# A change to a kernel

A Trainium2 kernel in raw Bass. Each change is traced through the code before it is run; then its result is given, and at the end why.

## The inputs

From the reference program:

~~~python
kernel_name = 'mk_vit_tower_d1_tok_img1024_r4_a5115e'
~~~

The reference program's inputs, by name, type and shape:

~~~text
x: float32 [64, 3, 96, 96]
L0_tok_W: float32 [256, 768]
L0_tok_b: float32 [256]
L0_attn_wq: float32 [256, 256]
L0_attn_bq: float32 [256]
L0_attn_wk: float32 [256, 256]
L0_attn_bk: float32 [256]
L0_attn_wv: float32 [256, 256]
L0_attn_bv: float32 [256]
L0_attn_wo: float32 [256, 256]
L0_attn_bo: float32 [256]
L0_attn_gamma: float32 [256]
L0_attn_beta: float32 [256]
L0_ffn_gate_w: float32 [256, 8]
L0_ffn_w1: float32 [8, 256, 1024]
L0_ffn_w2: float32 [8, 1024, 256]
~~~

## The kernel

This version passes the check below. Parts that the changes do not touch are left out, as marked.

~~~python
from contextlib import ExitStack
import numpy as np
import concourse.bass as bass
from concourse import mybir
F32 = mybir.dt.float32
F32R = mybir.dt.float32r
PARTS = ((0, 0), (0, 1), (1, 0))
ALU = mybir.AluOpType
ACT = mybir.ActivationFunctionType
AX = mybir.AxisListType.X
P = 128
B, C, IMG, PATCH = 64, 3, 96, 16
G = IMG // PATCH
N = G * G
D = 256
KD = D // P
KF = C * PATCH * PATCH // P
HEADS, HD = 16, 16
# ... lines 19 to 21 left out
UB = 6
UT = UB * N
NU = -(-B // UB)
LASTB = B - (NU - 1) * UB
TT = 3 * N
T = NU * UT
# ... lines 28 to 43 left out
def shape_masks():
# ... lines 45 to 52 left out
    m[:, M_M8:M_M8 + AB] = np.arange(P)[:, None] // HD == np.arange(AB)[None, :]
# ... lines 54 to 57 left out
        body(i, i, 1)
    pairs = (units - 4) // 2
    with eng.Fori(0, pairs) as p:
        body(p * 2 + 2, 0, p + 2)
        body(p * 2 + 3, 1, p + 2)
    for i in range(2 * pairs + 2, units):
        body(i, i % 2, i // 2 + 1)
def last_unit(i):
    return isinstance(i, int) and i == NU - 1
def build(nc, x, tok_w, tok_b, wq, bq, wk, bk, wv, bv, wo, bo, gamma, beta, gate_w, w1, w2, masks, out):
    def dram(name, shape):
        return nc.dram_tensor(name, shape, F32).ap()
    q_d = dram("q_scratch", [NU * UB, D, N])
    k_d = dram("k_scratch", [NU * UB, D, N])
    v_d = dram("v_scratch", [T, D])
    c_d = dram("c_scratch", [T, D])
    spt_d = dram("spt_scratch", [NU * 2, TT, 2 * TT])
    q_store, k_store = (t.rearrange("b (h p) t -> h p b t", p=P) for t in (q_d, k_d))
    q_load, k_load = (t.rearrange("b (d j) t -> (b d) (j t)", d=HD) for t in (q_d, k_d))
    c_view = c_d[0:B * N, :].rearrange("t e -> (t e)").rearrange("(b m h q d) -> h q (b m) d", b=B, h=2, q=N, d=HD)
    v_flat = v_d.rearrange("t e -> (t e)")
    top = ExitStack()
    with top:
        def sem(name):
            return top.enter_context(nc.semaphore(name))
        def sb(ctx, name, shape):
            return ctx.enter_context(nc.sbuf_tensor(name, shape, F32))
        def sbr(ctx, name, shape):
            return ctx.enter_context(nc.sbuf_tensor(name, shape, F32R))
        def parts(ctx, name, shape):
            return [sbr(ctx, name + "_hi", shape), sbr(ctx, name + "_lo", shape)]
        def psum(ctx, name):
            return ctx.enter_context(nc.psum_tensor(name, [P, 512], F32))
# ... lines 91 to 98 stand in the diff
        hb = sb(top, "hb", [TT, 2 * NU, D])
        x1b = sb(top, "x1b", [TT, 2 * NU, D])
        s_const = sem("const_in")
# ... lines 102 to 108 stand in the diff
        WTS = 14
        s_x = [sem("x_in0"), sem("x_in1")]
        s_wTt, s_wTc = sem("wT_transposed"), sem("wT_copied")
        s_hve = sem("h_var_eps")
# ... lines 113 to 119 stand in the diff
        s_qk, s_qkc, s_v, s_vc = sem("qk_done"), sem("qk_copied"), sem("v_done"), sem("v_copied")
        s_qkst, s_vst = sem("qk_stored"), sem("v_stored")
        s_wTl, s_pTl, s_x1Tl = sem("wT_low"), sem("patches_low"), sem("x1T_low")
        s_bq4, s_wp = sem("bq_scaled"), sem("weights_permuted")
        cs = [sb(top, f"cs{k}", [P, AB, AI, HD]) for k in range(2)]
        cN = [sb(top, f"cN{k}", [TT, 2, D]) for k in range(2)]
        s_c_in = [sem("ctx_in0"), sem("ctx_in1")]
        stage = ExitStack()
        qs = sb(stage, "qs", [P, KD, UT])
        ks = sb(stage, "ks", [P, KD, UT])
        vs = sb(stage, "vs", [TT, 2, D])
        qst = [sb(stage, f"qst{k}", [P, HEADS, N]) for k in range(2)]
        kst = [sb(stage, f"kst{k}", [P, HEADS, N]) for k in range(2)]
        vb = [sb(stage, f"vb{k}", [TT, 3, HEADS, 3, HD + 1]) for k in range(2)]
        Qc = [sb(stage, f"Qc{k}", [P, HEADS * N]) for k in range(2)]
        Kbd0 = sb(stage, "Kbd0", [P, HEADS, AB, N])
        Kc = sb(stage, "Kc", [P, HEADS * N])
        SC, PT, PV = bank[0:4], bank[6:8], bank[4:6]
        s_q_in = [sem("qk_in0"), sem("qk_in1")]
        s_v_in = [sem("v_in0"), sem("v_in1")]
        s_z, s_one, s_zb, s_pad = sem("values_zeroed"), sem("value_ones"), sem("banks_zeroed"), sem("padding_zeroed")
        s_Qc, s_Kc, s_Kbd = sem("Q_ordered"), sem("K_ordered"), sem("K_blocked")
        s_S, s_red, s_sub, s_exp = sem("scores_done"), sem("max_done"), sem("max_subtracted"), sem("exp_done")
        s_T, s_Tc, s_PV, s_rc, s_ctx = sem("probs_turned"), sem("probsT_copied"), sem("PV_done"), sem("rec_done"), sem("ctx_done")
        s_cst = [sem("ctx_stored0"), sem("ctx_stored1")]
        def load_qk(sp, i, par):
            for dst, src in ((qst, q_load), (kst, k_load)):
                sp.dma_start(dst[par][:].rearrange("p j t -> p (j t)"), src[bass.ds(i * P, P), :]).then_inc(s_q_in[par], 16)
        def load_v(sp, i, par):
            for s in range(AB):
                t0 = (i * AB + s) * N
                src = v_flat[bass.ds(t0 * D, N * D)].rearrange("(g k d) -> k g d", k=N, d=HD)
                r0 = s % 3 * N
                sp.dma_start(vb[par][r0:r0 + N, s // 3, :, s % 3, 0:HD], src).then_inc(s_v_in[par], 16)
# ... lines 154 to 161 left out
                                  qst[par][:].rearrange("p j t -> p t j")).then_inc(s_Qc, 1)
        def block_keys(Kbd, quarters=range(4)):
            mask = mk[:, M_M8:M_M8 + AB].unsqueeze(1).unsqueeze(3).to_broadcast([P, 4, AB, N])
            kg = Kc[:].rearrange("p (g k) -> p g k", k=N)
            for q in quarters:
                nc.gpsimd.tensor_tensor(Kbd[:, 4 * q:4 * q + 4], mask,
                                        kg[:, 4 * q:4 * q + 4, :].unsqueeze(2).to_broadcast([P, 4, AB, N]),
                                        ALU.mult).then_inc(s_Kbd, 1)
        def load_contexts(sp, i, par):
            src = c_d[bass.ds(i * UT, UT), :].rearrange("(u t) e -> t u e", u=2)
            sp.dma_start(cN[par][:], src).then_inc(s_c_in[par], 16)
        def store_projected(sp, j):
            sp.wait_ge(s_vc, j + 1)
            sp.wait_ge(s_qkc, j * 4 + 4)
            part_waits(sp)
            sp.dma_start(v_d[bass.ds(j * UT, UT), :].rearrange("(u t) e -> t u e", u=2), vs[:]).then_inc(s_vst, 16)
            for dst, src in ((q_store, qs), (k_store, ks)):
                for h in range(KD):
                    sp.dma_start(dst[h][:, bass.ds(j * UB, UB), :],
                                 src[:, h, :].rearrange("p (b t) -> p b t", t=N)).then_inc(s_qkst, 16)
        def store_contexts(sp, i, par):
            sp.wait_ge(s_ctx, (i + 1) * AI)
            part_waits(sp)
            for h in range(2):
                sp.dma_start(c_view[h][:, bass.ds(i * AB * AI, AB * AI), :],
                             cs[par][64 * h:64 * h + N].rearrange("p s m d -> p (s m) d")).then_inc(s_cst[par], 16)
        with ExitStack() as ctx, nc.allow_non_contiguous_dma(reason="bias columns"):
            XP = C * UB * G
            xraw = [sb(ctx, f"xraw{k}", [XP, PATCH * IMG]) for k in range(2)]
            xr = sb(ctx, "xr", [XP, G, PATCH * PATCH])
            wnat = sb(ctx, "wnat", [P, KD, C * PATCH * PATCH])
            wT = parts(ctx, "wT", [P, KF, D])
# ... lines 194 to 200 stand in the diff
            mv = sb(ctx, "mv", [TT, 2, 2])
            rs = sb(ctx, "rs", [TT, 2])
            ve = sb(ctx, "ve", [TT, 2])
            def patch_block(q, gg):
# ... lines 205 to 211 stand in the diff
                    def load_x(i, par):
                        nb = LASTB if isinstance(i, int) and i == NU - 1 else UB
                        for c in range(C):
                            src = x[bass.ds(i * UB, nb), c, :, :].rearrange("b (g r) w -> b g (r w)", g=G)
                            sp.dma_start(xraw[par][c * UB * G:c * UB * G + nb * G, :], src).then_inc(s_x[par], 16)
                    sp.dma_start(wnat[:], tok_w.rearrange("(h p) f -> p h f", p=P)).then_inc(s_const, 16)
# ... lines 218 to 229 stand in the diff
                    def body(i, par, uses):
                        sp.wait_ge(s_xr, i + 1)
                        if not (isinstance(i, int) and i >= NU - 2):
                            load_x(i + 2, par)
                        if not (isinstance(i, int) and i == 0):
                            store_projected(sp, i - 1)
                        if isinstance(i, int) and i >= NU - 2:
                            k = i - (NU - 2)
                            sp.wait_ge(s_qkst, 64 * 3)
                            sp.wait_ge(s_vst, 16 * 3)
                            sp.wait_ge(s_one, 2)
                            load_qk(sp, k, k)
                            load_v(sp, k, k)
                    over_units(sp, body)
                @block.gpsimd
                def _(pool):
                    nc.gpsimd.memset(nh[:], -0.5).then_inc(s_nh, 1)
                    for k in range(2):
                        nc.gpsimd.memset(vb[k][:], 0.0).then_inc(s_z, 1)
                    pool.wait_ge(s_nh, 1)
                    pool.wait_ge(s_wts, WTS * 16)
# ... lines 251 to 256 stand in the diff
                    pool.wait_ge(s_Kc, 1)
                    block_keys(Kbd0, (0, 1))
                @block.tensor
                def _(pe):
                    pe.wait_ge(s_const, 32)
                    for k in range(KF):
                        for h in range(KD):
                            last = nc.tensor.transpose(bank[k // 2][:, (k % 2) * D + h * P:(k % 2) * D + (h + 1) * P],
                                                       wnat[:, h, k * P:(k + 1) * P], ident)
                    last.then_inc(s_wTt, 1)
                    pe.wait_ge(s_wTl, 3)
                    def patches(i, par, uses):
                        pe.wait_ge(s_xr, i + 1)
                        pe.wait_ge(s_pTl, i * 3)
                        part_waits(pe)
                        for q in range(3):
                            for n in range(4):
                                last = nc.tensor.transpose(bank[q][:, n * XP:(n + 1) * XP],
                                                           xr[:, 2 * q + n // 2, n % 2 * P:(n % 2 + 1) * P], ident[0:XP, 0:XP])
                            last.then_inc(s_pT, 1)
                    def turn_normed(j):
                        pe.wait_ge(s_x1, j + 1)
                        pe.wait_ge(s_vc, j)
                        for h in range(KD):
                            for u in range(2):
                                last = nc.tensor.transpose(x1T_ps[:, h * UT + u * TT:h * UT + (u + 1) * TT],
                                                           x1s[:, u, h * P:(h + 1) * P], ident[0:TT, 0:TT])
                        last.then_inc(s_x1T, 1)
                    def project(j):
                        if isinstance(j, int) and j == 0:
                            pe.wait_ge(s_wp, 6 * KD)
                        pe.wait_ge(s_x1Tl, j + 1)
                        for u in range(2):
                            for k in range(KD):
                                for a, b in PARTS:
                                    last = nc.tensor.matmul(v_ps[0:TT, u * D:(u + 1) * D], x1Ts[a][:, k, u * TT:(u + 1) * TT],
                                                            wv_p[b][:, k, :], start=(k == 0 and (a, b) == PARTS[0]),
                                                            stop=(k == KD - 1 and (a, b) == PARTS[-1]))
                        last.then_inc(s_v, 1)
                        pe.wait_ge(s_qkc, j * 4)
                        for w, ps in ((wq_p, q_ps), (wk_p, k_ps)):
                            for h in range(KD):
                                for k in range(KD):
                                    for a, b in PARTS:
                                        last = nc.tensor.matmul(ps[:, h * UT:(h + 1) * UT], w[a][:, k, h * P:(h + 1) * P],
                                                                x1Ts[b][:, k, :], start=(k == 0 and (a, b) == PARTS[0]),
                                                                stop=(k == KD - 1 and (a, b) == PARTS[-1]))
                            last.then_inc(s_qk, 1)
# ... lines 305 to 329 stand in the diff
                    pe.wait_ge(s_wts, WTS * 16)
                    over_units(pe, body)
                    turn_normed(NU - 1)
                    project(NU - 1)
                @block.scalar
                def _(act):
                    act.wait_ge(s_wTt, 1)
                    for k in range(3):
                        nc.scalar.activation(wT[0][:, 2 * k:2 * k + 2, :], bank[k][:].rearrange("p (k n) -> p k n", k=2),
                                             ACT.Copy).then_inc(s_wTc, 1)
                    def patches(i):
                        for k in range(3):
                            act.wait_ge(s_pT, i * 3 + k + 1)
                            for gg in range(2):
                                src, dst = patch_block(k, gg)
                                last = nc.scalar.activation(dst[0], src, ACT.Copy)
                            last.then_inc(s_pTc, 1)
                    def copy_normed(j):
                        act.wait_ge(s_x1T, j + 1)
                        nc.scalar.activation(x1Ts[0][:], x1T_ps[:, 0:2 * UT].rearrange("p (k t) -> p k t", k=2),
                                             ACT.Copy).then_inc(s_x1Tc, 1)
                    def queries_keys(j):
                        act.wait_ge(s_qkst, j * 64)
                        for n, (dst, ps, scale) in enumerate(((qs, q_ps, HD ** -0.5), (ks, k_ps, 1.0))):
# ... lines 354 to 366 stand in the diff
                            patches(i + 1)
                        if lag:
                            queries_keys(i - 1)
                    patches(0)
                    act.wait_ge(s_wts, WTS * 16)
                    act.wait_ge(s_bq4, 1)
                    over_units(act, body)
                    copy_normed(NU - 1)
                    queries_keys(NU - 1)
                @block.vector
                def _(dve):
                    def regroup(i, par, uses):
                        dve.wait_ge(s_x[par], uses * 16 * C)
                        dve.wait_ge(s_pT, i * 3)
                        nc.vector.tensor_copy(xr[:].rearrange("p g (r w) -> p g r w", w=PATCH),
                                              xraw[par][:].rearrange("p (r g w) -> p g r w", g=G, w=PATCH)).then_inc(s_xr, 1)
                    def low_patches(i):
                        for k in range(3):
                            dve.wait_ge(s_pTc, i * 3 + k + 1)
                            for gg in range(2):
                                src, dst = patch_block(k, gg)
                                last = nc.vector.tensor_tensor(dst[1], src, dst[0], ALU.subtract)
                            last.then_inc(s_pTl, 1)
                    def low_normed(j):
                        dve.wait_ge(s_x1Tc, j + 1)
                        nc.vector.tensor_tensor(x1Ts[1][:], x1T_ps[:, 0:2 * UT].rearrange("p (k t) -> p k t", k=2),
                                                x1Ts[0][:], ALU.subtract).then_inc(s_x1Tl, 1)
                    regroup(0, 0, 1)
                    for k in range(3):
                        dve.wait_ge(s_wTc, k + 1)
                        nc.vector.tensor_tensor(wT[1][:, 2 * k:2 * k + 2, :], bank[k][:].rearrange("p (k n) -> p k n", k=2),
# ... lines 398 to 404 stand in the diff
                                  src[:, k].rearrange("p (j d) -> p d j", d=HD)) for dst, src in ((wq_p, wq_s), (wk_p, wk_s))]
                        views.append(([t[:, k] for t in wv_p], wv_s[:, k]))
                        for dst, src in views:
                            nc.vector.tensor_copy(dst[0], src).then_inc(s_wp, 1)
                            count += 1
                            dve.wait_ge(s_wp, count)
                            nc.vector.tensor_tensor(dst[1], src, dst[0], ALU.subtract).then_inc(s_wp, 1)
                            count += 1
                    dve.wait_ge(s_z, 2)
                    for k in range(2):
                        ones = mk[0:TT, M_A3:M_A3 + 3].unsqueeze(1).to_broadcast([TT, 3 * HEADS, 3])
                        nc.vector.tensor_copy(vb[k][:, :, :, :, HD].rearrange("p c g s -> p (c g) s"), ones).then_inc(s_one, 1)
                    def copy_values(j):
                        dve.wait_ge(s_v, j + 1)
                        dve.wait_ge(s_vst, j * 16)
                        nc.vector.tensor_tensor(vs[:], v_ps[0:TT, :].rearrange("p (u e) -> p u e", u=2), two(bv_bc),
                                                ALU.add).then_inc(s_vc, 1)
# ... lines 422 to 436 stand in the diff
                            nc.vector.bn_aggr(mv[:, u, :], st[:, u, :]).then_inc(s_hag, 1)
                        dve.wait_ge(s_hag, (i + 1) * 2)
                        nc.vector.tensor_scalar(ve[:], mv[:, :, 1], LN_EPS, None, ALU.add).then_inc(s_hve, 1)
                        if not (isinstance(i, int) and i == 0):
                            copy_values(i - 1)
# ... lines 442 to 455 stand in the diff
                        fill = 1.0 if k in (4, 5) else 0.0
                        nc.vector.memset(bank[k][:], fill).then_inc(s_zb, 1)
        with ExitStack() as ctx:
            Kbd = [Kbd0, sb(ctx, "Kbd1", [P, HEADS, AB, N])]
            mx = [sb(ctx, f"mx{k}", [P, AB]) for k in range(4)]
            pr = [sb(ctx, f"probs{k}", [P, AB * N]) for k in range(4)]
            pT = [sb(ctx, f"probsT{k}", [TT, 3 * P]) for k in range(2)]
            rc = [sb(ctx, f"rc{k}", [P, AB]) for k in range(2)]
            pad = sb(ctx, "pad", [T - B * N, D])
            width = [TT, TT, (AB - 6) * N]
            def item(i, par, m):
                if m < AI:
                    return i, par, m
                return None if isinstance(i, int) and i == AU - 1 else (i + 1, 1 - par, m - AI)
            with nc.Block() as block:
                @block.sync
                def _(sp):
                    store_projected(sp, NU - 1)
                    sp.wait_ge(s_pad, 1)
                    sp.dma_start(c_d[B * N:T, :], pad[:]).then_inc(s_cst[0], 16)
                    def body(i, par, uses):
                        if not (isinstance(i, int) and i >= AU - 2):
                            sp.wait_ge(s_Kc, i + 1)
                            sp.wait_ge(s_Qc, i + 1)
                            if isinstance(i, int) and i == 0:
                                sp.wait_ge(s_qkst, 64 * NU)
                                sp.wait_ge(s_vst, 16 * NU)
                            load_qk(sp, i + 2, par)
                        if not (isinstance(i, int) and i >= AU - 2):
                            sp.wait_ge(s_PV, (i + 1) * AI)
                            part_waits(sp)
                            load_v(sp, i + 2, par)
# ... lines 488 to 506 left out
                def _(dve):
# ... lines 508 to 520 left out
                    def values_of(m):
                        return PV[m % 2][:, 0:AB * (HD + 1)].rearrange("p (s d) -> p s d", d=HD + 1)
                    def invert_sums(i, par, m):
                        dve.wait_ge(s_PV, i * AI + m + 1)
                        nc.vector.reciprocal(rc[m % 2][:], values_of(m)[:, :, HD]).then_inc(s_rc, 1)
                    def context(i, par, m, uses):
# ... lines 527 to 529 left out
                        nc.vector.tensor_tensor(cs[par][:, :, m], values_of(m)[:, :, 0:HD],
                                                rc[m % 2][:].unsqueeze(2).to_broadcast([P, AB, HD]), ALU.mult).then_inc(s_ctx, 1)
# ... lines 532 to 555 left out
                def _(act):
# ... lines 557 to 559 left out
                    def copy_turned(i, par, m):
# ... lines 561 to 564 left out
                        nc.scalar.activation(pT[m % 2][:], PT[m % 2][0:TT, 0:3 * P], ACT.Copy).then_inc(s_Tc, 1)
# ... lines 566 to 577 left out
                def _(pe):
# ... lines 579 to 591 left out
                    def turn(i, par, m):
# ... lines 593 to 596 left out
                        for c in range(3):
                            last = nc.tensor.transpose(PT[b][0:width[c], c * P:(c + 1) * P],
                                                       pr[m % 4][:, c * TT:c * TT + width[c]], ident)
                        last.then_inc(s_T, 1)
                    def values(i, par, m):
# ... lines 602 to 605 left out
                        for h in range(2):
                            for c in range(3):
                                w, k = width[c], width[c] // N * (HD + 1)
                                last = nc.tensor.matmul(PV[b][64 * h:64 * h + N, 51 * c:51 * c + k],
                                                        pT[b][0:w, c * P + 64 * h:c * P + 64 * h + N],
# ... lines 611 to 632 left out
        S = {n: sem(n) for n in names}
        s_w1, s_w2 = sem("w1_in"), sem("w2_in")
        s_zy, s_low = sem("xin_zeroed"), sem("low_bf16")
        BF16 = mybir.dt.bfloat16
        SPTs = sb(top, "SPTs", [TT, 2, 2 * TT])
        xinT = sb(top, "xinT", [P, KD, E, PSLOTS])
        w1s = sb(top, "w1s", [P, KD, HID])
        w2s = sb(top, "w2s", [P, KH, D])
        s_l1 = sem("l1_done")
        s_w1h, s_w1l, s_w2h, s_w2l = sem("w1_hi"), sem("w1_lo"), sem("w2_hi"), sem("w2_lo")
        QW = KD * HID // 4
        w1p = parts(top, "w1", [P, KD, HID])
# ... lines 645 to 657 left out
        with ExitStack() as ctx:
            cT = [sb(ctx, f"cT{k}", [P, KD, UT]) for k in range(2)]
            n1 = sb(ctx, "n1", [TT, 2, D])
            x2 = [sb(ctx, f"x2_{k}", [TT, 2, D]) for k in range(2)]
            x2T = sb(ctx, "x2T", [P, KD, UT])
# ... lines 663 to 678 left out
            o_ps, x2T_ps, cT_ps, B_ps, xin_ps, spt_ps = bank[0], bank[1], bank[2], bank[3:5], bank[5:7], bank[7]
# ... lines 680 to 688 left out
            with nc.Block() as block:
# ... lines 690 to 704 left out
                def _(pool):
# ... lines 706 to 712 left out
                    def spreadable(j, par):
                        pool.wait_ge(S["p_done"], j + 1)
                        pool.wait_ge(S["Bp_done"], j * 2)
                        for u in range(2):
                            nc.gpsimd.tensor_tensor(X[:, u], pr[par][:, u, :].unsqueeze(2).to_broadcast([TT, E, N]), i36,
                                                    ALU.mult).then_inc(S["X_done"], 1)
                    def weighted_slots(j, par):
                        pool.wait_ge(S["SPT_done"], j)
                        for u in range(2):
                            pool.wait_ge(S["S_done"], j * 2 + u + 1)
                            nc.gpsimd.tensor_tensor(SP[:, u], Sm[:, u], pr[par][:, u, :].unsqueeze(2).to_broadcast([TT, E, TS]),
                                                    ALU.mult).then_inc(S["SP_done"], 1)
                    def body(i, par, uses):
                        here, one, two = stages(i)
                        if here:
                            norms(i)
                        if two:
# ... lines 730 to 734 left out
                def _(dve):
                    def stats(i, src, st, mv, ve, name, between=lambda step: None):
                        for u in range(2):
                            nc.vector.bn_stats(st[:, u, :], src[:, u, :]).then_inc(S[name + "_bn"], 1)
# ... lines 739 to 741 left out
                        for u in range(2):
                            nc.vector.bn_aggr(mv[:, u, :], st[:, u, :]).then_inc(S[name + "_ag"], 1)
                        between(2)
                        dve.wait_ge(S[name + "_ag"], (i + 1) * 2)
                        nc.vector.tensor_scalar(ve[:], mv[:, :, 1], LN_EPS, None, ALU.add).then_inc(S[name + "_ve"], 1)
                    def residual(i):
# ... lines 748 to 751 left out
                        for u in range(2):
                            nc.vector.scalar_tensor_tensor(out=n1[:, u, :], in0=r[:, u, :], scalar=mvA[:, u, 0:1], in1=ga_bc,
                                                           op0=ALU.subtract, op1=ALU.mult).then_inc(S["n1_done"], 1)
                    def stream(i, between):
                        dve.wait_ge(S["r_rs"], i + 1)
                        dve.wait_ge(S["n1_done"], (i + 1) * 2)
                        for u in range(2):
                            hu = hb[:, bass.ds(i * 2 + u, 1), :].squeeze(1)
                            nc.vector.scalar_tensor_tensor(out=hu, in0=n1[:, u, :], scalar=rsA[:, u:u + 1], in1=hu,
                                                           op0=ALU.mult, op1=ALU.add).then_inc(S["h2_done"], 1)
# ... lines 762 to 764 left out
                        stats(i, hb[:, bass.ds(i * 2, 2), :], stB, mvB, veB, "h2", between)
                    def shift(i):
                        dve.wait_ge(S["h2_rs"], i + 1)
                        dve.wait_ge(S["x2_done"], i)
                        nc.vector.scalar_tensor_tensor(out=nm[:], in0=mvB[:, :, 0], scalar=-1.0, in1=rsB[:],
                                                       op0=ALU.mult, op1=ALU.mult).then_inc(S["h2_nm"], 1)
# ... lines 771 to 778 left out
                    def gate_sum(j):
                        dve.wait_ge(S["g_exp"], j + 1)
                        nc.vector.tensor_reduce(gs[:], ge[:], AX, ALU.add).then_inc(S["g_sum"], 1)
# ... lines 782 to 784 left out
                    def gate_probs(j, par):
# ... lines 786 to 788 left out
                        nc.vector.tensor_tensor(pr[par][:], ge[:], gr[:].unsqueeze(2).to_broadcast([TT, 2, E]),
                                                ALU.mult).then_inc(S["p_done"], 1)
# ... lines 791 to 794 left out
                    def count(j):
                        for u in range(2):
                            dve.wait_ge(S["eq_done"], j * 2 + u + 1)
                            nc.vector.tensor_tensor(eq[:, u], eq[:, u], lowb[:], ALU.mult).then_inc(S["eqL_done"], 1)
                        for u in range(2):
                            dve.wait_ge(S["gt_done"], j * 2 + u + 1)
                            dve.wait_ge(S["eqL_done"], j * 2 + u + 1)
                            nc.vector.tensor_tensor(gt[:, u], gt[:, u], eq[:, u], ALU.add).then_inc(S["cnt_done"], 1)
                    def rank_sum(j, u):
                        dve.wait_ge(S["cnt_done"], j * 2 + u + 1)
                        nc.vector.tensor_reduce(rank[:, u, :], gt[:, u], AX, ALU.add).then_inc(S["rank_done"], 1)
# ... lines 806 to 812 left out
                    def body(i, par, uses):
                        here, one, two = stages(i)
                        comparisons = [(0, ALU.is_equal, eq, "eq_done"), (0, ALU.is_gt, gt, "gt_done"),
                                       (1, ALU.is_equal, eq, "eq_done"), (1, ALU.is_gt, gt, "gt_done")]
                        def next_comparison(step=None):
                            if two:
# ... lines 819 to 822 left out
                        while two and comparisons:
                            next_comparison()
                        if two:
# ... lines 826 to 830 left out
                        if two:
# ... lines 832 to 834 left out
                        if two:
# ... lines 836 to 839 left out
                        if two:
# ... lines 841 to 849 left out
                def _(act):
# ... lines 851 to 853 left out
                    def norm(i, par):
# ... lines 855 to 857 left out
                        for u in range(2):
                            last = nc.scalar.activation(x2[par][:, u, :], hb[:, bass.ds(i * 2 + u, 1), :].squeeze(1), ACT.Identity,
                                                        bias=nm[:, u:u + 1], scale=rsB[:, u:u + 1])
                        last.then_inc(S["x2_done"], 1)
                    def gathered(j):
                        for u in range(2):
                            act.wait_ge(S["xin_done"], j * 2 + u + 1)
                            for h in range(KD):
                                last = nc.scalar.activation(xinT[:, h, :, bass.ds((j * 2 + u) * TS, TS)],
# ... lines 867 to 875 left out
                        act.dma_start(spt_d[bass.ds(j * 2, 2)].rearrange("u p n -> p u n"), SPTs[:]).then_inc(S["SPT_stored"], 16)
                    def copy_context(i, par):
# ... lines 878 to 880 left out
                        nc.scalar.activation(cT[par][:], cT_ps[:, 0:2 * UT].rearrange("p (k t) -> p k t", k=2),
                                             ACT.Copy).then_inc(S["c_copied"], 1)
                    def body(i, par, uses):
                        here, one, two = stages(i)
# ... lines 885 to 890 left out
                        if two:
                            gathered(i - 2)
                        if here:
                            act.wait_ge(S["x2T_done"], i + 1)
                            nc.scalar.activation(x2T[:], x2T_ps[:, 0:2 * UT].rearrange("p (k t) -> p k t", k=2),
# ... lines 896 to 901 left out
                def _(pe):
                    def turn_context(i, par, uses):
                        pe.wait_ge(s_c_in[par], uses * 16)
                        pe.wait_ge(S["c_copied"], i)
                        for h in range(KD):
                            for u in range(2):
                                last = nc.tensor.transpose(cT_ps[:, h * UT + u * TT:h * UT + (u + 1) * TT],
                                                           cN[par][:, u, h * P:(h + 1) * P], ident[0:TT, 0:TT])
                        last.then_inc(S["c_turned"], 1)
                    def project(i, par, u):
                        pe.wait_ge(S["c_copied"], i + 1)
                        pe.wait_ge(S["n1_done"], i * 2)
                        for k in range(KD):
                            nc.tensor.matmul(o_ps[0:TT, u * D:(u + 1) * D], cT[par][:, k, u * TT:(u + 1) * TT],
                                             wo_s[:, k, :], start=(k == 0), stop=False)
                        nc.tensor.matmul(o_ps[0:TT, u * D:(u + 1) * D], ident[0:TT, 0:TT],
                                         x1b[:, bass.ds(i * 2 + u, 1), :].rearrange("p o e -> p (o e)"),
# ... lines 919 to 943 left out
                    def turn_slots(j):
# ... lines 945 to 947 left out
                        for u in range(2):
                            for q in range(2):
                                last = nc.tensor.transpose(spt_ps[0:TT, (2 * u + q) * TT:(2 * u + q + 1) * TT],
                                                           SP[:, u, 4 * q:4 * q + 4, :].rearrange("p e s -> p (e s)"),
                                                           ident[0:TT, 0:TT])
                        last.then_inc(S["SPT_done"], 1)
                    def body(i, par, uses):
                        here, one, two = stages(i)
# ... lines 956 to 964 left out
                        if two:
# ... lines 966 to 969 left out
                        if here:
                            pe.wait_ge(S["x2_done"], i + 1)
                            pe.wait_ge(S["x2T_copied"], i)
                            for h in range(KD):
                                for u in range(2):
                                    last = nc.tensor.transpose(x2T_ps[:, h * UT + u * TT:h * UT + (u + 1) * TT],
                                                               x2[par][:, u, h * P:(h + 1) * P], ident[0:TT, 0:TT])
# ... lines 977 to 982 left out
        s_gelu, s_y, s_yc = sem("gelu_done"), sem("y_done"), sem("y_copied")
        s_xh, s_xl, s_hh, s_hl = sem("xin_hi"), sem("xin_lo"), sem("hidden_hi"), sem("hidden_lo")
        HS = SLOTS // 2
        with ExitStack() as ctx:
            w2p = parts(ctx, "w2", [P, KH, D])
# ... lines 988 to 990 left out
            with nc.Block() as block:
# ... lines 992 to 999 left out
                def _(sp):
                    with sp.Fori(1, E) as e:
                        sp.wait_ge(s_w1l, e * 4)
                        sp.dma_start(w1s[:], w1[bass.ds(e, 1)].rearrange("o (k p) n -> p (o k) n", p=P)).then_inc(s_w1, 16)
                        sp.wait_ge(s_w2l, e * KH)
                        sp.dma_start(w2s[:], w2[bass.ds(e, 1)].rearrange("o (k p) n -> p (o k) n", p=P)).then_inc(s_w2, 16)
                    sp.wait_ge(S["SPT_stored"], NU * 16)
                @block.tensor
                def _(pe):
                    def body(e):
                        for m in range(KH):
                            if m == 0:
                                pe.wait_ge(s_w1l, (e + 1) * 4)
                            for n in range(2):
# ... lines 1014 to 1018 left out
                                for k in range(KD):
                                    for a, b in PARTS:
                                        last = nc.tensor.matmul(bank[j][:, 0:HS], w1p[a][:, k, m * P:(m + 1) * P],
                                                                xp[b][:, k, n * HS:(n + 1) * HS],
                                                                start=(k == 0 and (a, b) == PARTS[0]),
                                                                stop=(k == KD - 1 and (a, b) == PARTS[-1]))
                                last.then_inc(s_l1, 1)
                        pe.wait_ge(s_w2l, (e + 1) * KH)
                        for f in range(KD):
                            for n in range(2):
                                pe.wait_ge(s_yc, e * 4)
                                for m in range(KH):
                                    if f == 0:
                                        pe.wait_ge(s_hl, e * 16 + 2 * m + n + 1)
                                    for a, b in PARTS:
                                        last = nc.tensor.matmul(bank[4 + 2 * f + n][:, 0:HS], w2p[a][:, m, f * P:(f + 1) * P],
                                                                hp[b][:, m, n * HS:(n + 1) * HS],
                                                                start=(m == 0 and (a, b) == PARTS[0]),
                                                                stop=(m == KH - 1 and (a, b) == PARTS[-1]))
# ... lines 1038 to 1040 left out
                def _(act):
                    def body(e):
                        act.wait_ge(s_w2, (e + 1) * 16)
                        act.wait_ge(s_y, e * 4)
                        for m in range(KH):
                            nc.scalar.activation(w2p[0][:, m], w2s[:, m], ACT.Copy).then_inc(s_w2h, 1)
                            for n in range(2):
# ... lines 1048 to 1051 left out
                                nc.scalar.activation(hf[i % 4][:], bank[i % 4][:, 0:HS], ACT.Gelu).then_inc(s_gelu, 1)
# ... lines 1053 to 1065 left out
                def _(dve):
                    def split_tokens(e):
                        def half(t, n):
                            return t[:, :, n * HS:(n + 1) * HS].unsqueeze(2)
                        src = [xinT[:, :, bass.ds(e, 1), n * HS:(n + 1) * HS] for n in range(2)]
# ... lines 1071 to 1079 left out
                    def body(e):
# ... lines 1081 to 1091 left out
                        for f in range(KD):
                            for n in range(2):
                                dve.wait_ge(s_y, e * 4 + 2 * f + n + 1)
                                nc.vector.tensor_copy(xinT[:, f, bass.ds(e, 1), n * HS:(n + 1) * HS],
                                                      bank[4 + 2 * f + n][:, 0:HS].unsqueeze(1)).then_inc(s_yc, 1)
                    split_tokens(0)
                    experts(dve, body)
        s_spt = [sem("spt_in0"), sem("spt_in1")]
        s_ys, s_yt, s_ysl, s_comb, s_out = sem("y_gathered"), sem("y_turned"), sem("y_slots"), sem("combined"), sem("summed")
        s_ost = [sem("out_stored0"), sem("out_stored1")]
        with ExitStack() as ctx:
            spt = [sb(ctx, f"spt{k}", [TT, 2, 2 * TT]) for k in range(2)]
            ys = [sb(ctx, f"ys{k}", [P, 2, KD, E, TS]) for k in range(2)]
            ysl = [sb(ctx, f"ysl{k}", [TT, 2, 2, D]) for k in range(2)]
            os_ = [sb(ctx, f"os{k}", [TT, 2, D]) for k in range(2)]
            YT, CB = (bank[0:2], bank[2:4]), bank[4:6]
            with nc.Block() as block:
                @block.sync
                def _(sp):
                    def load(i, par):
                        sp.dma_start(spt[par][:], spt_d[bass.ds(i * 2, 2)].rearrange("u p n -> p u n")).then_inc(s_spt[par], 16)
# ... lines 1113 to 1115 left out
                    def body(i, par, uses):
# ... lines 1117 to 1120 left out
                        if isinstance(i, int) and i == NU - 1:
                            t0 = i * UT
# ... lines 1123 to 1125 left out
                        else:
                            sp.dma_start(rows[bass.ds(i * UT, UT), :].rearrange("(u t) e -> t u e", u=2), os_[par][:]).then_inc(s_ost[par], 16)
# ... lines 1128 to 1131 left out
                def _(pe):
                    def turn(i, par):
# ... lines 1134 to 1136 left out
                        for u in range(2):
                            for q in range(2):
                                for f in range(KD):
                                    last = nc.tensor.transpose(YT[par][u][0:TT, q * D + f * P:q * D + (f + 1) * P],
                                                               ys[par][:, u, f, 4 * q:4 * q + 4, :].rearrange("p e s -> p (e s)"), ident)
                        last.then_inc(s_yt, 1)
                    def body(i, par, uses):
# ... lines 1144 to 1149 left out
                        for u in range(2):
                            for q in range(2):
                                last = nc.tensor.matmul(CB[par][0:TT, u * D:(u + 1) * D], spt[par][:, u, q * TT:(q + 1) * TT],
# ... lines 1153 to 1167 left out
                def _(dve):
                    def tile_slots(i, par):
                        if not (isinstance(i, int) and i < 2):
                            dve.wait_ge(s_yt, i - 1)
                        for u in range(2):
                            for f in range(KD):
                                last = nc.vector.tensor_copy(ys[par][:, u, f], xinT[:, f, :, bass.ds((i * 2 + u) * TS, TS)])
# ... lines 1175 to 1177 left out
                    def body(i, par, uses):
# ... lines 1179 to 1182 left out
                        nc.vector.tensor_tensor(os_[par][:], CB[par][0:TT, :].rearrange("p (u e) -> p u e", u=2),
                                                hb[:, bass.ds(i * 2, 2), :], ALU.add).then_inc(s_out, 1)
# ... lines 1185 to 1187 left out
def kernel(**inputs):
# ... lines 1189 to 1198 left out
    args.append(nc.dram_tensor("out_0", (B, N, D), F32, kind="ExternalOutput").ap())
# ... lines 1200 to 1202 left out
~~~

## The check

Each version is built for the chip and then run in the instruction-level simulator with its race detector on. The run must end, and the outputs must be finite and agree with the reference within bounds. A version can fail by a data race, a semaphore race, a deadlock, NaN or inf, wrong values, a read of memory that it has not written, or a refusal by the build. The simulator fills memory that was never written with NaN and refuses most reads of bytes that still belong to an earlier tile.

## Change 1, to the kernel above

~~~diff
--- before.py
+++ after.py
@@ -91,8 +91,8 @@
         bank = [psum(top, f"bank{i}") for i in range(8)]
         mk = sb(top, "mk", [P, M_END])
         ident = mk[:, M_ID:M_ID + P]
-        colb = sb(top, "colb", [P, 3, KD])
-        rowb = sb(top, "rowb", [TT, 4, D])
+        colb = sb(top, "colb", [P, 2, KD])
+        rowb = sb(top, "rowb", [TT, 5, D])
         wo_s = sb(top, "wo_s", [P, KD, D])
         gate_s = sb(top, "gate_s", [P, KD, E])
         nh = sb(top, "nh", [TT, 2])
@@ -102,7 +102,7 @@
         s_parted = sem("waits_parted")
         def part_waits(eng):
             eng.sem_inc(s_parted, 1)
-        bv_bc, bo_bc, ga_bc, be_bc = (rowb[:, k, :] for k in range(4))
+        bv_bc, bo_bc, ga_bc, be_bc, tb_bc = (rowb[:, k, :] for k in range(5))
         def two(ap):
             return ap.unsqueeze(1).to_broadcast([TT, 2, D])
         s_wts = sem("weights_in")
@@ -113,7 +113,7 @@
         s_nh = sem("minus_half")
         s_xr = sem("pixels_regrouped")
         s_pT, s_pTc = sem("patches_transposed"), sem("patches_copied")
-        s_hT, s_hTc = sem("hT_done"), sem("hT_copied")
+        s_hP = sem("h_product_done")
         s_h, s_hbn, s_hag, s_hrs, s_x1, s_hb = (sem(n) for n in ("h_done", "h_bn", "h_aggr", "h_rstd", "x1_done", "hb_done"))
         s_x1b = sem("x1b_done")
         s_x1T, s_x1Tc = sem("x1T_done"), sem("x1T_copied")
@@ -194,7 +194,7 @@
             wq_s, wk_s, wv_s = (sb(ctx, n, [P, KD, D]) for n in ("wq_s", "wk_s", "wv_s"))
             wq_p, wk_p, wv_p = (parts(ctx, n, [P, KD, D]) for n in ("wq_p", "wk_p", "wv_p"))
             pT = parts(ctx, "pT", [P, KF, UT])
-            hTs = sb(ctx, "hTs", [P, KD, UT])
+            hs = sb(ctx, "hs", [TT, 2, D])
             x1s = sb(ctx, "x1s", [TT, 2, D])
             x1Ts = parts(ctx, "x1Ts", [P, KD, UT])
             st = sb(ctx, "st", [TT, 2, 6])
@@ -205,7 +205,7 @@
                 src = bank[q][:, gg * 2 * XP:(gg + 1) * 2 * XP].rearrange("p (f c r) -> p f c r", f=2, c=C)
                 dst = [t[:].rearrange("p (c f) (r g) -> p g f c r", c=C, g=G)[:, 2 * q + gg] for t in pT]
                 return src, dst
-            hT_ps, h_ps, x1T_ps, q_ps, k_ps, v_ps = bank[3], bank[4], bank[5], bank[6], bank[7], bank[5]
+            h_ps, x1T_ps, q_ps, k_ps, v_ps = bank[4], bank[5], bank[6], bank[7], bank[5]
             with nc.Block() as block:
                 @block.sync
                 def _(sp):
@@ -218,12 +218,11 @@
                     sp.dma_start(mk[:], masks).then_inc(s_const, 16)
                     load_x(0, 0)
                     load_x(1, 1)
-                    sp.dma_start(colb[:, 0, :], tok_b.rearrange("(h p) -> p h", p=P)).then_inc(s_wts, 16)
-                    for k, v in ((1, bq), (2, bk)):
+                    for k, v in ((0, bq), (1, bk)):
                         for h in range(KD):
                             src = v.rearrange("(j h d o) -> h d j o", h=KD, d=HD // KD, o=1)[h]
                             sp.dma_start(colb[:, k, h:h + 1], src).then_inc(s_wts, 16)
-                    for k, v in enumerate((bv, bo, gamma, beta)):
+                    for k, v in enumerate((bv, bo, gamma, beta, tok_b)):
                         sp.dma_start(rowb[:, k, :], v.partition_broadcast(TT)).then_inc(s_wts, 16)
                     for dst, v in ((wq_s, wq), (wk_s, wk), (wv_s, wv), (wo_s, wo), (gate_s, gate_w)):
                         sp.dma_start(dst[:], v.rearrange("(k p) n -> p k n", p=P)).then_inc(s_wts, 16)
@@ -251,6 +250,7 @@
                     def body(i, par, uses):
                         pool.wait_ge(s_hve, i + 1)
                         nc.gpsimd.tensor_tensor(rs[:], ve[:], nh[:], ALU.pow).then_inc(s_hrs, 1)
+                        nc.gpsimd.tensor_tensor(hb[:, bass.ds(i * 2, 2), :], hs[:], two(be_bc), ALU.add).then_inc(s_hb, 1)
                         pool.wait_ge(s_x1, i + 1)
                         nc.gpsimd.tensor_tensor(x1b[:, bass.ds(i * 2, 2), :], x1s[:], two(bo_bc), ALU.add).then_inc(s_x1b, 1)
                     over_units(pool, body)
@@ -305,25 +305,18 @@
                     def body(i, par, uses):
                         lag = not (isinstance(i, int) and i == 0)
                         pe.wait_ge(s_pTl, (i + 1) * 3)
-                        for h in range(KD):
+                        pe.wait_ge(s_h, i)
+                        for u in range(2):
                             for k in range(KF):
                                 for a, b in PARTS:
-                                    last = nc.tensor.matmul(hT_ps[:, h * UT:(h + 1) * UT], wT[a][:, k, h * P:(h + 1) * P],
-                                                            pT[b][:, k, :], start=(k == 0 and (a, b) == PARTS[0]),
+                                    last = nc.tensor.matmul(h_ps[0:TT, u * D:(u + 1) * D], pT[a][:, k, u * TT:(u + 1) * TT],
+                                                            wT[b][:, k, :], start=(k == 0 and (a, b) == PARTS[0]),
                                                             stop=(k == KF - 1 and (a, b) == PARTS[-1]))
-                        last.then_inc(s_hT, 1)
+                        last.then_inc(s_hP, 1)
                         if lag:
                             turn_normed(i - 1)
                         if not last_unit(i):
                             patches(i + 1, 1 - par, uses + par)
-                        pe.wait_ge(s_hTc, (i + 1) * 2)
-                        pe.wait_ge(s_hb, i)
-                        pe.wait_ge(s_x1, i)
-                        for u in range(2):
-                            for h in range(KD):
-                                last = nc.tensor.transpose(h_ps[0:TT, u * D + h * P:u * D + (h + 1) * P],
-                                                           hTs[:, h, u * TT:(u + 1) * TT], ident)
-                        last.then_inc(s_h, 1)
                         if lag:
                             project(i - 1)
                     patches(0, 0, 1)
@@ -354,13 +347,9 @@
                             act.wait_ge(s_qk, j * 2 + n + 1)
                             for h in range(KD):
                                 nc.scalar.activation(dst[:, h, :], ps[:, h * UT:(h + 1) * UT], ACT.Identity,
-                                                     bias=colb[:, n + 1, h:h + 1], scale=scale).then_inc(s_qkc, 1)
+                                                     bias=colb[:, n, h:h + 1], scale=scale).then_inc(s_qkc, 1)
                     def body(i, par, uses):
                         lag = not (isinstance(i, int) and i == 0)
-                        act.wait_ge(s_hT, i + 1)
-                        for h in range(KD):
-                            nc.scalar.activation(hTs[:, h, :], hT_ps[:, h * UT:(h + 1) * UT], ACT.Identity,
-                                                 bias=colb[:, 0, h:h + 1]).then_inc(s_hTc, 1)
                         if lag:
                             copy_normed(i - 1)
                         if not last_unit(i):
@@ -398,7 +387,7 @@
                                                 wT[0][:, 2 * k:2 * k + 2, :], ALU.subtract).then_inc(s_wTl, 1)
                     low_patches(0)
                     dve.wait_ge(s_wts, WTS * 16)
-                    nc.vector.tensor_scalar(colb[:, 1, :], colb[:, 1, :], HD ** -0.5, None, ALU.mult).then_inc(s_bq4, 1)
+                    nc.vector.tensor_scalar(colb[:, 0, :], colb[:, 0, :], HD ** -0.5, None, ALU.mult).then_inc(s_bq4, 1)
                     count = 0
                     for k in range(KD):
                         views = [([t[:, k].rearrange("p (d j) -> p d j", d=HD) for t in dst],
@@ -422,15 +411,17 @@
                     def body(i, par, uses):
                         if not last_unit(i):
                             regroup(i + 1, 1 - par, uses + par)
+                        dve.wait_ge(s_hP, i + 1)
+                        dve.wait_ge(s_hb, i)
+                        nc.vector.tensor_tensor(hs[:], h_ps[0:TT, :].rearrange("p (u e) -> p u e", u=2), two(tb_bc),
+                                                ALU.add).then_inc(s_h, 1)
                         if not (isinstance(i, int) and i == 0):
                             low_normed(i - 1)
                         if not last_unit(i):
                             low_patches(i + 1)
                         dve.wait_ge(s_h, i + 1)
                         for u in range(2):
-                            nc.vector.bn_stats(st[:, u, :], h_ps[0:TT, u * D:(u + 1) * D]).then_inc(s_hbn, 1)
-                        nc.vector.tensor_tensor(hb[:, bass.ds(i * 2, 2), :], h_ps[0:TT, :].rearrange("p (u e) -> p u e", u=2),
-                                                two(be_bc), ALU.add).then_inc(s_hb, 1)
+                            nc.vector.bn_stats(st[:, u, :], hs[:, u, :]).then_inc(s_hbn, 1)
                         dve.wait_ge(s_hbn, (i + 1) * 2)
                         part_waits(dve)
                         for u in range(2):
@@ -442,14 +433,13 @@
                         dve.wait_ge(s_hrs, i + 1)
                         dve.wait_ge(s_x1b, i)
                         for u in range(2):
-                            last = nc.vector.tensor_scalar(x1s[:, u, :], h_ps[0:TT, u * D:(u + 1) * D], mv[:, u, 0:1],
+                            last = nc.vector.tensor_scalar(x1s[:, u, :], hs[:, u, :], mv[:, u, 0:1],
                                                            rs[:, u:u + 1], ALU.subtract, ALU.mult)
                         last.then_inc(s_x1, 1)
                     over_units(dve, body)
                     low_normed(NU - 1)
                     order(dve, 0, 0, 1)
                     dve.wait_ge(s_pTl, NU * 3)
-                    dve.wait_ge(s_hTc, NU * 2)
                     copy_values(NU - 1)
                     dve.wait_ge(s_vc, NU)
                     for k in range(6):
~~~

### Trace

1. Hunks in order.
- `colb` goes from 3 to 2 columns and `rowb` from 4 to 5 rows. The unpack gains `tb_bc`.
- `s_hT` and `s_hTc` go and `s_hP` comes.
- `hTs` [P,2,216] becomes `hs` [TT,2,256]. `hT_ps` (bank 3) is dropped and `h_ps` stays in bank 4.
- The loads shift indices and add `tok_b` as row 4.
- Pool takes over the `hb` add.
- PE multiplies straight into `h_ps` and loses the transposes with their waits on `s_hTc`, `s_hb`, `s_x1`.
- ACT loses the `hTs` copy and the `s_hT` wait, and its bias index becomes `n`.
- DVE scales `colb[:, 0, :]`, adds the bias into `hs`, then reads `hs` for statistics and `x1s`. The tail wait on `s_hTc` goes.

2. Weight counting. The old count is 1 + 2*2 + 4 + 5 = 14. The new count is 2*2 + 5 + 5 = 14, equal to `WTS = 14`. The waits at `WTS * 16` = 224 are met only when all loads are in.

3. Column indices. `bq` lands in column 0 and `bk` in column 1. DVE scales column 0 and ACT reads `colb[:, n, h:h + 1]` with n=0 for q at scale 0.25 and n=1 for k. ACT waits `s_bq4`. The pairs agree.

4. Space. `colb` loses 8 B, `rowb` gains 1024 B and `hs` gains 2048 - 1728 = 320 B, so the growth is 1336 B per partition. The total cannot be formed because many allocations are left out.

5. Product shapes. `pT[a][:, k, u*TT:(u+1)*TT]` is [128,108] and `wT[b][:, k, :]` is [128,256]; the output is [108,256] at columns 0 or 256 of bank 4. Both operands are F32R in SBUF, and 2*256 fp32 is exactly one bank. `wT` holds weights as [feature, d] from `wnat` transposes at column `(k%2)*D + h*P`, so the product is tokens by D. Token order is that of `pT`, (image row, g), which the former transpose also kept. PARTS gives hi·hi, hi·lo, lo·hi, the same set of products as before with operand roles swapped.

6. Accumulation bits. Does the start of u=1 damage u=0? The Trainium skill's PSUM page says a first matmul clears the bits over the whole bank, not the data. All 18 matmuls of u=0 precede it, so nothing of u=0 is still accumulating. The first start of each half covers its 256 columns. Clean.

7. Bank 4 between PE and DVE. Trip i=0: PE waits `s_h` 0, writes, `s_hP`=1; DVE waits `s_hP` 1, reads, `s_h`=1. Trip i=1: PE waits `s_h` >= 1, which only the completed add of unit 0 supplies. Trip 10: `s_h` >= 10, then DVE `s_hP` >= 11. PE writes and DVE reads never overlap. Nothing else reads bank 4 now; `bn_stats`, pool and `x1s` read `hs`.

8. The lost `s_hT` wait on ACT. Can `patches(i + 1)` on ACT overwrite `pT[0]` while product i reads it? ACT waits `s_pT` >= (i+1)*3+k+1, raised by PE's `patches(i + 1)`, issued after product i. The tensor engine page states that matmuls complete in program order, so product i is over. DVE's reading of `pT[0]` in `low_patches(i)` is over too, since PE waits `s_pTl` >= (i+1)*3 before those transposes. `pT[1]` is written after `s_pTc`, later still. ACT's other lost duty was bank 3, which now has no user before the memset.

9. Pool's new add. It follows `pool.wait_ge(s_hve, i + 1)`. DVE produced `s_hve` after `s_h` >= i+1, `bn_stats`, `s_hbn` and `s_hag`, so `hs` has landed. `be_bc` is covered by pool's `s_wts` wait. Operands are all SBUF, legal for GpSimd. It neither reads what pool just wrote (`rs`) nor overlaps another slot of `hb`. The Block's end lies before later reads of `hb` in other blocks.

10. Overwriting `hs`. Unit i+1's add waits `s_hb` >= i+1, which closes pool's read. The `bn_stats` reads closed at the `s_hbn` wait. What of `x1s(i)`, which reads `hs` on DVE near the end of body i? The waits between are `s_x[par]`, `s_pT` >= (i+2)*3, `s_hP` >= i+2 and `s_hb` >= i+1. None depends on `s_x1` = i+1, since PE waits on that only in `turn_normed(i)`, after product i+1. So this is a write after a read on one engine with no semaphore between.

11. Does that reuse break? The skill says the DVE queue is strict FIFO and that the next op does not start until the pipe empties; it warns about read-after-write, where a result is not yet visible. Here the earlier instruction only reads `hs`. Its input is consumed before the later instruction starts writing. For i=0, `regroup(2)` also sits between; before the last unit nothing does, but the same order holds. The passing code's `dve.wait_ge(s_vc, NU)` before the memsets is a wait of this very kind, so some doubt stays about how strictly the detector treats one engine's own reads.

12. `hs` read after write. `dve.wait_ge(s_h, i + 1)` stands before `bn_stats`, closing visibility for both statistics and `x1s`. `mv` and `rs` follow the unchanged `s_hag` and `s_hrs` waits. Is `mv` still protected from `bn_aggr(i+1)`? `low_normed(i)` waits on `s_x1Tc`, which passes through PE's wait on `s_x1` >= i+1. It is. For `rs`, pool waits `s_hve` i+2, behind `x1s(i)` on DVE's queue.

13. Liveness, trip 0. DVE regroups unit 1, PE finishes product 0, DVE adds. PE `patches(1)` needs `s_xr` 2 and `s_pTl` 3, both given. ACT copies, DVE does `low_patches(1)`, statistics; pool raises `s_hrs` and `s_hb`; DVE writes `x1s`.
Trip 5: PE product needs `s_pTl` 18 (from DVE trip 4) and `s_h` 5. `turn_normed(4)` needs `s_x1` 5 and `s_vc` 4, all from DVE trip 4; its `copy_values(3)` needs `s_v` 4 from PE's `project(3)` in trip 4, already ahead. DVE trip 5 needs `s_hP` 6 and `s_hb` 5, then `s_x1Tc` 5, which PE and ACT supply without waiting on DVE's later work.
Trip 10: no patches; `turn_normed(9)`, `project(9)`, then the tail for 10 needs `s_x1` 11. No cycle appears.

14. Tail memsets. Bank 3 is untouched. Bank 4's last access, the add of unit 10, was waited through `s_h` >= 11. Banks 0-2 and 5 keep `s_pTl` and `s_vc`; no wait on a removed name is left in the printed lines.

15. Operands of the DVE add: one PSUM input, one SBUF broadcast from `two(tb_bc)`, both at partition 0; output fp32 in SBUF. Legal. `tok_b` indexes d, matching `hs`'s last axis. The last unit's unloaded `xraw` rows hold unit 8's finite pixels.

16. Weighing. No certain fault was found. The riskiest new access is the rewrite of `hs` in unit i+1: pool's read is closed by `dve.wait_ge(s_hb, i)`, and DVE's own `x1s` read by queue order alone. The remaining exposure is a race report on that same-engine reuse, and less so SBUF space in the unprinted total. The forecast is a pass.

Verdict before the run: it passes the check (chance of passing: 80 in 100).

### Result

The version failed with a data race.

~~~text
RaceCondition: Single-core race (core 0)
WRITE(hs) without proper synchronization with prior op READ(hs) which is DVE instruction #39, but this WRITE is only synchronized with DVE instructions through #38.
Prior Instruction I-1313 : DVE TensorScalarPtr wait:S[x1b_done]>=0 out=[dt.float32@x1s_set:[[512, 108], [1, 256]]] in=[dt.float32@hs_set:[[512, 108], [1, 256]], dt.float32@mv_set:[[4, 108], [1, 1]], dt.float32@rs_set:[[2, 108], [1, 1]]] op0=AluOpType.subtract reverse0=False op1=AluOpType.mult reverse1=False apply_transpose=False is_tensor_scalar_addr=False is_scalar_tensor_tensor=False is_tensor_tensor_scan=False negate_second_output=False 
Current Instruction I-1320 : DVE TensorTensor wait:S[hb_done]>=1 out=[dt.float32@hs_set:[[512, 108], [1, 512]]] in=[dt.float32@bank4_set:[[512, 108], [1, 512]], dt.float32@rowb_set+1024:[[1280, 108], [0, 2], [1, 256]]] op=AluOpType.add  update:S[h_done]++1
~~~

## Trying a fix

Step 10 found it; step 11 wrongly let queue order close it. I-1313 is `x1s(0)`, u=0, DVE #39; I-1320 is unit 1's add into `hs`, covered only through #38. The add needs its own `s_x1` >= `i`, whose increment follows both halves' reads.

~~~diff
--- before.py
+++ after.py
@@ -413,4 +413,5 @@
                             regroup(i + 1, 1 - par, uses + par)
                         dve.wait_ge(s_hP, i + 1)
+                        dve.wait_ge(s_x1, i)
                         dve.wait_ge(s_hb, i)
                         nc.vector.tensor_tensor(hs[:], h_ps[0:TT, :].rearrange("p (u e) -> p u e", u=2), two(tb_bc),
~~~

Before unit i's add, `s_x1` >= `i` completes both `x1s` halves of unit i-1, so DVE's last reads of `hs` are closed. The count comes from the preceding trip and is 0 at the start, so no cycle arises, and no space is added. `mv`, `rs` and `st` keep their waits. What remains is a later fault hidden by the stop at unit 1, or one in a left-out line; a pass is likely. Chance of passing: 88 in 100.

The patched version passed the check.

The run confirms that `dve.wait_ge(s_x1, i)` ends the race and brings no deadlock at any unit; the patched version was not run on a chip. The wait cures the fault as the check defines it. It keeps the whole change and gives up only the freedom of the add into `hs` to start before DVE's own `x1s` reads have signalled completion.

## Why change 1 failed

The check's rule decides the case: a DVE write over bytes that DVE itself read needs a wait that counts the read or an explicit drain between them, and queue order does not stand in for either. Before the change DVE only read `h_ps` in the unit loop. PE rewrote it behind `pe.wait_ge(s_x1, i)`, which the change removed.

Whether a chip would be harmed is unclear. The Trainium skill's PSUM page calls the queue strict FIFO. Its VectorE page says that the next op does not start until the pipe empties, yet also that an op not held starts earlier. The stale reads measured there are read-after-write, so they settle no write-after-read of this kind.

The trace in hindsight. Step 10 found the exact pair: "a write after a read on one engine with no semaphore between". Step 11 then closed it with "the next op does not start until the pipe empties", assuming that queue order satisfies the race detector. It passed over the VectorE page's sentence that an op that is not held starts earlier. The printed code pointed the other way: `dve.wait_ge(s_vc, NU)` guards DVE memsets against DVE's own read of `v_ps`. Step 11 noticed that and left it as doubt.

Step 11 also leaned on `regroup(2)` lying between for i=0. It issues between them, but no wait that leads to unit 1's add counts its completion, `s_xr` 3: PE waits for that in `patches(2)`, after product 1. So it adds no order before the add.

Step 12 holds for `mv`, but its wait on `s_x1Tc` in `low_normed(i)` stands after the `hs` write and before `bn_aggr`. It protects `bn_aggr` and comes too late for the add. The patched version passed with that part unchanged.

To carry over. When a buffer's rewriting moves from PE to the DVE that also reads it, the producer's old wait on that reader or one that covers the same reads, at DVE or at a step that DVE waits for, or an explicit drain on DVE, must still come before the rewrite. Require an explicit drain on DVE, or a wait that counts an increment made by the last DVE read or by a compute instruction behind it in DVE's queue, since this check does not accept queue order for it.
